# A change to a kernel

A Trainium2 kernel in Tile for eight cores. Each change is traced through the code before it is run; then its result is given, and at the end why.

## The inputs

From the reference program:

~~~python
kernel_name = 'mk_prb_d2_jaxref_r8_97765e'
~~~

The reference program's inputs, by name, type and shape, before any split over the cores:

~~~text
L0_attn_x: bfloat16 [4, 1024, 128]
L0_attn_wq: bfloat16 [128, 128]
L0_attn_aq: bfloat16 [16, 128]
L0_attn_bq: bfloat16 [128, 16]
L0_attn_wk: bfloat16 [128, 128]
L0_attn_ak: bfloat16 [16, 128]
L0_attn_bk: bfloat16 [128, 16]
L0_attn_wv: bfloat16 [128, 128]
L0_attn_av: bfloat16 [16, 128]
L0_attn_bv: bfloat16 [128, 16]
L0_attn_wo: bfloat16 [128, 128]
L0_attn_ao: bfloat16 [16, 128]
L0_attn_bo: bfloat16 [128, 16]
L0_ffn_Wr: bfloat16 [128, 8]
L0_ffn_W1: bfloat16 [8, 128, 512]
L0_ffn_W2: bfloat16 [8, 512, 128]
L0_ffn_W3: bfloat16 [8, 128, 512]
L1_attn_W: bfloat16 [768, 128]
L1_attn_b: bfloat16 [768]
L1_attn_Wd: bfloat16 [128, 256]
L1_ffn_gate_w: bfloat16 [128, 8]
L1_ffn_gate_b: bfloat16 [8]
L1_ffn_w1: bfloat16 [8, 128, 512]
L1_ffn_b1: bfloat16 [8, 512]
L1_ffn_w2: bfloat16 [8, 512, 128]
L1_ffn_b2: bfloat16 [8, 128]
~~~

## The kernel

This version passes the check below.

~~~python
import concourse.bass as bass
from concourse import mybir
from concourse.masks import make_identity
AF = mybir.ActivationFunctionType
ALU = mybir.AluOpType
BF = mybir.dt.bfloat16
F32 = mybir.dt.float32
U32 = mybir.dt.uint32
AX = mybir.AxisListType
ET = mybir.EngineType
GROUPS = [
    [(0, 0, 512)],
    [(1, 0, 448), (7, 448, 64)],
    [(2, 0, 384), (6, 384, 128)],
    [(3, 0, 320), (5, 320, 192)],
    [(4, 0, 256)],
]
def input_shard_spec():
    return {"L0_attn_x": (("core_a", "core_b"), None, None)}
def kernel(tc, ins, outs):
    nc = tc.nc
    V, S, G, T = nc.vector, nc.scalar, nc.gpsimd, nc.tensor
    with tc.sbuf_pool(name="cst", bufs=1) as cst, tc.sbuf_pool(name="wk", bufs=2) as wk:
        _body(tc, nc, V, S, G, T, cst, wk, ins, outs)
def _body(tc, nc, V, S, G, T, cst, wk, ins, outs):
    ins = {k: v[tuple(slice(None) for _ in v.shape)] for k, v in ins.items()}
    def sb(name, shape, dt=F32):
        return cst.tile(list(shape), dt, name=name)
    ld = nc.sync.dma_start
    x_all = sb("x_all", [128, 8, 128], BF)
    w4 = sb("w4", [128, 4, 128], BF)
    a4 = sb("a4", [16, 4, 128], BF)
    b4 = sb("b4", [128, 4, 16], BF)
    wr_b = sb("wr_b", [128, 2, 8], BF)
    W1 = sb("W1", [128, 8, 512], BF)
    W3 = sb("W3", [128, 8, 512], BF)
    W2 = sb("W2", [128, 8, 4, 128], BF)
    U1 = sb("U1", [128, 8, 512], BF)
    U2 = sb("U2", [128, 8, 4, 128], BF)
    x_src = ins["L0_attn_x"].rearrange("b (m h q c) d -> (b h) m q (c d)", h=2, q=16, c=4)
    for h in range(2):
        [nc.scalar, nc.sync][h].dma_start(out=x_all[:, 4 * h:4 * h + 4, :].rearrange("p c d -> p (c d)"), in_=x_src[h])
    def ld_w(i):
        n = "kqvo"[i]
        ld(out=w4[:, i, :], in_=ins["L0_attn_w" + n])
        ld(out=b4[:, i, :], in_=ins["L0_attn_b" + n])
        ld(out=a4[:, i, :], in_=ins["L0_attn_a" + n])
    def ld_e(W, n, lo, hi):
        ld(out=W[:, lo:hi], in_=ins["L0_ffn_" + n][lo:hi].rearrange("e d f -> d e f"))
    ld_w(0)
    ld_w(1)
    ld(out=wr_b[:, 0, :], in_=ins["L0_ffn_Wr"])
    ld_e(W1, "W1", 0, 2)
    ld_w(2)
    ld_e(W1, "W1", 2, 4)
    ld_e(W1, "W1", 4, 8)
    ld_w(3)
    ld_e(W3, "W3", 0, 4)
    ld(out=W2[:, 0:4], in_=ins["L0_ffn_W2"][0:4].rearrange("e (p b) d -> p e b d", b=4))
    ld(out=wr_b[:, 1, :], in_=ins["L1_ffn_gate_w"])
    wg = sb("wg", [128, 6, 128], BF)
    ld(out=wg[:], in_=ins["L1_attn_W"].rearrange("(k p) d -> p k d", p=128))
    wd = sb("wd", [128, 256], BF)
    ld(out=wd[:], in_=ins["L1_attn_Wd"])
    gb_b = sb("gb_b", [128, 8], BF)
    ld(out=gb_b[:], in_=ins["L1_ffn_gate_b"].unsqueeze(0).partition_broadcast(128).rearrange("p o e -> p (o e)"))
    b2_b = sb("b2_b", [16, 128], BF)
    for k in range(2):
        ld(out=b2_b[8 * k:8 * k + 8], in_=ins["L1_ffn_b2"])
    bg_b = sb("bg_b", [128, 6], BF)
    ld(out=bg_b[:], in_=ins["L1_attn_b"].rearrange("(k p) -> p k", p=128))
    b1_b = sb("b1_b", [128, 8, 4], BF)
    ld(out=b1_b[:], in_=ins["L1_ffn_b1"].rearrange("e (p b) -> p e b", b=4))
    ld_e(W3, "W3", 4, 8)
    ld(out=W2[:, 4:8], in_=ins["L0_ffn_W2"][4:8].rearrange("e (p b) d -> p e b d", b=4))
    vaug = sb("vaug", [128, 8, 4, 4, 32], BF)
    id_f = sb("id_f", [128, 128])
    make_identity(nc, id_f[:])
    id_b = sb("id_b", [128, 128], BF)
    G.tensor_copy(id_b[:], id_f[:])
    msk2 = sb("msk2", [128, 2, 64], BF)
    G.memset(msk2[:], 1.0)
    G.affine_select(out=msk2[:], in_=msk2[:], pattern=[[64, 2], [1, 64]], compare_op=ALU.is_ge, fill=0.0, base=0, channel_multiplier=-1)
    iota8 = sb("iota8", [128, 8])
    G.iota(iota8[:], pattern=[[1, 8]], base=0, channel_multiplier=0, allow_small_or_imprecise_dtypes=True)
    ones_f = sb("ones_f", [128, 1])
    G.memset(ones_f[:], 1.0)
    perm = sb("perm", [128, 2, 128], BF)
    kmask = sb("kmask", [128, 4])
    msk = sb("msk", [128, 1, 64], BF)
    C = sb("C", [128, 2, 17])
    den01 = sb("den01", [128, 2])
    dperm = sb("dperm", [128, 128])
    def ln_rs(mv, rs):
        V.tensor_scalar(out=rs, in0=mv, scalar1=1e-5, scalar2=None, op0=ALU.add)
        S.activation(rs, rs, AF.Ln)
        S.activation(rs, rs, AF.Exp, scale=-0.5)
    def ln_apply(eng, out, x, m, r):
        eng.tensor_scalar(out=out, in0=x, scalar1=m, scalar2=r, op0=ALU.subtract, op1=ALU.mult)
    def router(lg, x32, wr, name, bias=None, eps=False, use_tanh=False):
        l = sb(name + "l", [128, 4, 8])
        if bias is None:
            V.tensor_copy(l[:], lg[:])
        else:
            V.tensor_tensor(out=l[:], in0=lg[:], in1=bias.unsqueeze(1).broadcast_to([128, 4, 8]), op=ALU.add)
        mx = sb(name + "mx", [128, 4, 8])
        ix = sb(name + "ix", [128, 4, 8], U32)
        for c in range(4):
            V.max(out=mx[:, c, :], in_=l[:, c, :])
        ex = sb(name + "ex", [128, 4, 8])
        V.tensor_tensor(out=ex[:], in0=mx[:], in1=mx[:, :, 0:1].broadcast_to([128, 4, 8]), op=ALU.subtract)
        for c in range(4):
            V.max_index(out=ix[:, c, :], in_max=mx[:, c, :], in_values=l[:, c, :])
        ixf = sb(name + "ixf", [128, 4, 2])
        V.tensor_copy(ixf[:], ix[:, :, 0:2])
        cb = sb(name + "cb", [128, 4, 8])
        cb2 = sb(name + "cb2", [128, 4, 8])
        io = iota8[:].unsqueeze(1).broadcast_to([128, 4, 8])
        for k, t in ((0, cb), (1, cb2)):
            V.tensor_tensor(out=t[:], in0=io, in1=ixf[:, :, k:k + 1].broadcast_to([128, 4, 8]), op=ALU.is_equal)
        yield
        if use_tanh:
            S.activation(ex[:], ex[:], AF.Tanh, scale=0.5)
        else:
            S.activation(ex[:], ex[:], AF.Exp)
        yield
        if use_tanh:
            om = sb(name + "om", [128, 4, 8])
            V.tensor_scalar(out=om[:], in0=ex[:], scalar1=-1.0, scalar2=1.0, op0=ALU.mult, op1=ALU.add)
            V.reciprocal(om[:], om[:])
            V.scalar_tensor_tensor(out=ex[:], in0=ex[:], scalar=1.0, in1=om[:], op0=ALU.add, op1=ALU.mult)
        den = sb(name + "den", [128, 4, 1])
        V.tensor_tensor(out=den[:], in0=ex[:, :, 0:1], in1=ex[:, :, 1:2], op=ALU.add)
        if eps:
            sm = sb(name + "sm", [128, 4, 1])
            V.reduce_sum(out=sm[:], in_=ex[:], axis=AX.X)
            V.scalar_tensor_tensor(out=den[:], in0=sm[:], scalar=1e-9, in1=den[:], op0=ALU.mult, op1=ALU.add)
        V.reciprocal(den[:], den[:])
        w = sb(name + "w", [128, 4, 2])
        V.tensor_tensor(out=w[:], in0=ex[:, :, 0:2], in1=den[:].broadcast_to([128, 4, 2]), op=ALU.mult)
        for k, t in ((0, cb), (1, cb2)):
            V.tensor_tensor(out=t[:], in0=t[:], in1=w[:, :, k:k + 1].broadcast_to([128, 4, 8]), op=ALU.mult)
        V.tensor_tensor(out=cb[:], in0=cb[:], in1=cb2[:], op=ALU.add)
        yield cb
    cbd = nc.dram_tensor("cbd", [8, 512], F32)
    with tc.manual_schedule(engines={ET.Activation, ET.PE, ET.DVE, ET.Pool, ET.SP}):
        pid_v = V.partition_id()
        h_v = pid_v % 2
        h_t = T.partition_id() % 2
        V.reduce_sum(out=kmask[:], in_=id_f[:].rearrange("p (i j d) -> p j i d", j=4, d=8), axis=AX.XY)
        V.tensor_copy(msk[:], msk2[:, bass.ds(h_v, 1), :])
        for j in range(4):
            o = 16 * (j % 2) + 8
            G.memset(vaug[:, :, j, :, o:o + 8], 1.0)
            G.memset(vaug[:, :, j, :, 24 - o:40 - o], 0.0)
        G.memset(perm[:], 0.0)
        for k in range(2):
            G.tensor_copy(perm[:, k, :].rearrange("p (i jj r) -> p i jj r", jj=2, r=16)[:, :, :, 0:8], id_b[:].rearrange("p (i k jj d) -> p k i jj d", k=2, jj=2, d=8)[:, k])
        V.reduce_sum(out=den01[:, 0:1], in_=id_f[:].rearrange("p (a t r) -> p t a r", t=2, r=8)[:, 1], axis=AX.XY)
        V.tensor_scalar(out=den01[:, 1:2], in0=den01[:, 0:1], scalar1=-1.0, scalar2=1.0, op0=ALU.mult, op1=ALU.add)
        for t in range(2):
            G.tensor_copy(dperm[:].rearrange("p (a t r) -> p t a r", t=2, r=8)[:, t], id_f[:].rearrange("p (a t r) -> p t a r", t=2, r=8)[:, 1])
        S.preload_act_table_set("natural_log_exp_and_others")
        with tc.psum_pool(name="ps", bufs=1) as ps:
            def bank(name, shape=(128, 512), dt=F32):
                return ps.tile(list(shape), dt, name=name, tag="hg", bufs=2)
            p4 = tc.psum_pool(name="p4", bufs=1)
            p4t = p4.__enter__()
            def bank2(name, shape=(128, 512), dt=F32):
                return p1t.tile(list(shape), dt, name=name, tag="y", bufs=4)
            def banky(name, shape=(128, 512), dt=F32):
                return ps.tile(list(shape), dt, name=name, tag="yy")
            def bankc(name, shape=(128, 512), dt=F32):
                return ps.tile(list(shape), dt, name=name, tag="cy")
            wmt = [bankc("wm")]
            def warm(n):
                for _ in range(n):
                    T.matmul(wmt[0][:, 0:128], lhsT=id_b[:], rhs=id_b[:], start=True, stop=True)
            bT = sb("bT", [16, 4, 128], BF)
            WT = sb("WT", [128, 4, 128], BF)
            fold_t = []
            def fold_a(lo, hi, ev):
                bt = bank("bt", (16, 4, 128), BF)
                fold_t.append(bt)
                for i in range(lo, hi):
                    T.transpose(bt[:, i, :], b4[:, i, :], id_b[:])
                ev(bT[:, lo:hi], bt[:, lo:hi])
            def fold_b(lo, hi, ev):
                wt = bank("wt", (128, 4, 128))
                for i in range(lo, hi):
                    T.matmul(wt[:, i, :], lhsT=w4[:, i, :], rhs=id_b[:], start=True, stop=False)
                    T.matmul(wt[:, i, :], lhsT=a4[:, i, :], rhs=bT[:, i, :], start=False, stop=True)
                ev(WT[:, lo:hi], wt[:, lo:hi])
            def s_16th(o, i):
                S.activation(o, i, AF.Copy, scale=1.0 / 16)
            def v_16th(o, i):
                V.tensor_scalar(out=o, in0=i, scalar1=1.0 / 16, scalar2=None, op0=ALU.mult)
            st = sb("st", [128, 8, 6])
            mva = sb("mva", [128, 8, 2])
            rsa = sb("rsa", [128, 8, 1])
            nmr = sb("nmr", [128, 8, 1])
            xna = sb("xna", [128, 8, 128], BF)
            xaT = sb("xaT", [128, 2, 512], BF)
            warm(16)
            fold_a(0, 2, lambda o, i: None)
            for h in range(2):
                lo, hi = 4 * h, 4 * h + 4
                for c in range(lo, hi):
                    V.bn_stats(out=st[:, c, :], in_=x_all[:, c, :])
                for c in range(lo, hi):
                    V.bn_aggr(out=mva[:, c, :], in_=st[:, c, :])
                ln_rs(mva[:, lo:hi, 1:2], rsa[:, lo:hi])
                if h == 0:
                    s_16th(bT[:, 0:2], fold_t[0][:, 0:2])
            V.scalar_tensor_tensor(out=nmr[:, 0:2], in0=mva[:, 0:2, 0:1], scalar=-1.0, in1=rsa[:, 0:2], op0=ALU.mult, op1=ALU.mult)
            for c in range(2):
                S.activation(xna[:, c, :], x_all[:, c, :], AF.Identity, bias=nmr[:, c, :], scale=rsa[:, c, :])
            warm(3)
            fold_b(0, 2, S.copy)
            warm(14)
            S.preload_act_table_set("silu_and_others")
            for c in range(2, 8):
                ln_apply(V, xna[:, c, :], x_all[:, c, :], mva[:, c, 0:1], rsa[:, c, :])
            for h in range(2):
                pta = bank("pta", (128, 4, 128), BF)
                for c in range(4):
                    T.transpose(pta[:, c, :], xna[:, 4 * h + c, :], id_b[:])
                V.tensor_copy(xaT[:, h, :].rearrange("d (p c) -> d c p", c=4), pta[:])
                warm(3)
            xo16 = sb("xo16", [128, 512], BF)
            KT = sb("KT", [128, 1024], BF)
            KTm = sb("KTm", [128, 4, 1024], BF)
            def kview(t, h):
                return t.rearrange("d (m h r) -> d m h r", h=2, r=64)[:, :, h, :]
            pks = []
            for h in range(2):
                pk = bank("pk")
                T.matmul(pk[:], lhsT=WT[:, 0, :], rhs=xaT[:, h, :], start=True, stop=True)
                pks.append(pk[:].rearrange("d (m r) -> d m r", r=64))
            pq = banky("pq")
            T.matmul(pq[:].unsqueeze(1), lhsT=WT[:, 1, :], rhs=xaT[:, bass.ds(h_t, 1), :], start=True, stop=True)
            QT = sb("QT", [128, 512], BF)
            V.tensor_copy(xo16[:].unsqueeze(1), xaT[:, bass.ds(h_v, 1), :])
            xoc16 = sb("xoc16", [128, 4, 128], BF)
            V.tensor_copy(xoc16[:], xo16[:].rearrange("d (p c) -> d c p", c=4))
            xoc = xoc16[:].rearrange("d c p -> d (c p)")
            steps = [(j, gi) for j in range(4) for gi in range(5)]
            NS = len(steps)
            sct, Pt, cur = {}, {}, {}
            def bank_s(name):
                return p4t.tile([128, 2, 512], F32, name=name, tag="sc", bufs=2)
            def score(s, h):
                j, gi = steps[s]
                sc = bank_s("scr")
                for kb, off, n in GROUPS[gi]:
                    for k in range(2):
                        i = 2 * h + k
                        T.matmul(sc[:, k, off:off + n], lhsT=KTm[32 * i:32 * i + 32, j, 128 * kb:128 * kb + 128], rhs=QT[32 * i:32 * i + 32, 512 - n:512], start=True, stop=True)
                sct[(s, h)] = sc
            def expo(s, h):
                j, gi = steps[s]
                if h == 0:
                    Pt[(j, gi)] = wk.tile([128, 4, 512], BF, name="P", tag="P", bufs=5)
                P = Pt[(j, gi)]
                wid = GROUPS[gi][-1][1] + GROUPS[gi][-1][2]
                S.activation(P[:, 2 * h:2 * h + 2, 0:wid], sct.pop((s, h))[:, :, 0:wid], AF.Exp, bias=-25.0, scale=1.0 / 8.0 ** 0.5)
                if h:
                    eng = V if s == NS - 1 else G
                    for kb, off, n in GROUPS[gi]:
                        eng.tensor_tensor(out=P[:, :, off:off + 64], in0=P[:, :, off:off + 64], in1=msk[:].broadcast_to([128, 4, 64]), op=ALU.mult)
            cds = [sb("cd%d" % k, [128, 512]) for k in range(2)]
            def pv_group(q):
                j, gi = divmod(q, 5)
                P = Pt.pop((j, gi))
                first, last = gi == 0 and j % 2 == 0, gi == 4 and j % 2 == 1
                if first:
                    cur["ctx"] = bankc("ctx")
                ctx = cur["ctx"]
                for kb, off, n in GROUPS[gi]:
                    for i in range(4):
                        T.matmul(ctx[32 * i:32 * i + 32, 512 - n:512], lhsT=vaug[:, kb, j, i, :], rhs=P[:, i, off:off + n], start=first, stop=last, skip_group_check=True)
                if last and j == 1:
                    V.tensor_copy(cds[0][:], ctx[:])
            hts, acs, xcs, cBs = {}, {}, {}, {}
            def xc_load(e):
                cBs[e] = wk.tile([128, 512], F32, name="cB", tag="cB", bufs=2)
                nc.sync.dma_start(out=cBs[e][:], in_=cbd[e:e + 1, :].partition_broadcast(128).rearrange("p o l -> p (o l)"))
            def xc(e):
                xcs[e] = sb("xc%d" % e, [128, 512], BF)
                G.tensor_tensor(out=xcs[e][:], in0=xo32[:].rearrange("d c p -> d (c p)"), in1=cBs.pop(e)[:], op=ALU.mult)
                if e + 2 < 8:
                    xc_load(e + 2)
            def ffn_h(p):
                ph = bank_s("ph")
                for k in range(2):
                    e, f = divmod(2 * p + k, 4)
                    T.matmul(ph[:, k, :], lhsT=W1[:, e, f::4], rhs=xoc, start=True, stop=True)
                hts[p] = ph
            def ffn_silu(p):
                t = wk.tile([128, 2, 512], BF, name="si", tag="si", bufs=16)
                S.activation(t[:], hts[p][:], AF.Silu)
                hts[p] = t
            def ffn_pg(b):
                e, f = divmod(b, 4)
                pg = bank("pg")
                T.matmul(pg[:], lhsT=W3[:, e, f::4], rhs=xcs[e][:], start=True, stop=True)
                ac = wk.tile([128, 512], BF, name="ac", tag="ac", bufs=7)
                V.tensor_tensor(out=ac[:], in0=hts[b // 2][:, b % 2, :], in1=pg[:], op=ALU.mult)
                acs[b] = ac
            yl = []
            def ffn_x():
                yl.append(banky("yl", (128, 4, 128)))
                T.matmul(yl[0][:].rearrange("p c d -> p (c d)"), lhsT=id_b[:], rhs=x_own[:].rearrange("p c d -> p (c d)"), start=True, stop=False, skip_group_check=True)
            def ffn_y(b):
                e, f = divmod(b, 4)
                ac = acs.pop(b)
                for c in range(4):
                    T.matmul(yl[0][:, c, :], lhsT=ac[:, 128 * c:128 * c + 128], rhs=W2[:, e, f, :], start=False, stop=False, skip_group_check=True)
            def tail_proj(h, k, cn, last):
                for c in range(2):
                    T.matmul(yl[0][:, 2 * h + c, :], lhsT=cn[:, c, :], rhs=Wo[:, k, :], start=False, stop=last and h == 1 and c == 1, skip_group_check=True)
            x_own = sb("x_own", [128, 4, 128], BF)
            mvo = sb("mvo", [128, 4, 1])
            rso = sb("rso", [128, 4, 1])
            xn = sb("xn", [128, 4, 128])
            xo32 = sb("xo32", [128, 4, 128])
            wr = sb("wr", [128, 2, 8])
            WgT = sb("WgT", [128, 6, 128], BF)
            WdT = sb("WdT", [128, 2, 128], BF)
            Wo = sb("Wo", [128, 2, 128], BF)
            y_sb = sb("y_sb", [128, 4, 128])
            cns, st8 = [], {}
            def own():
                V.tensor_copy(x_own[:], x_all[:, bass.ds(4 * h_v, 4), :])
                V.tensor_copy(mvo[:], mva[:, bass.ds(4 * h_v, 4), 0:1])
                V.tensor_copy(rso[:], rsa[:, bass.ds(4 * h_v, 4), :])
                V.tensor_copy(wr[:, 0], wr_b[:, 0])
                for c in range(4):
                    ln_apply(V, xn[:, c, :], x_own[:, c, :], mvo[:, c, :], rso[:, c, :])
            def own_T():
                pt = bankc("pt", (128, 4, 128))
                for c in range(4):
                    T.transpose(pt[:, c, :], xn[:, c, :], id_f[:])
                V.tensor_copy(xo32[:], pt[:])
            def values(n):
                pv = bank("pv", (128, 4, 128))
                for k in range(4):
                    kb = 4 * n + k
                    for h in range(2):
                        T.matmul(pv[64 * h:64 * h + 64, k, :], lhsT=xaT[:, h, 64 * kb:64 * kb + 64], rhs=WT[:, 2, :], start=True, stop=True)
                pvr = pv[:].rearrange("p k (i j d) -> p k i j d", j=4, d=8)
                for j in range(4):
                    o = 16 * (j % 2)
                    V.tensor_copy(vaug[:, 4 * n:4 * n + 4, j, :, o:o + 8], pvr[:, :, :, j, :])
            def ktm(j):
                V.tensor_scalar(out=KTm[:, j, :], in0=KT[:], scalar1=kmask[:, j:j + 1], scalar2=None, op0=ALU.mult)
            def logits0(lo, hi):
                if lo == 0:
                    st8["lg"] = banky("lgt", (128, 4, 8))
                for c in range(lo, hi):
                    T.matmul(st8["lg"][:, c, :], lhsT=xo32[:, c, :], rhs=wr[:, 0, :], start=True, stop=True)
                if hi == 4:
                    st8["r"] = router(st8["lg"], xo32, wr[:, 0, :], "r0", use_tanh=True)
                    next(st8["r"])
            def load_u():
                for e in range(0, 8, 4):
                    ld(out=U1[:, e:e + 4], in_=ins["L1_ffn_w1"][e:e + 4].rearrange("e d f -> d e f"))
                    ld(out=U2[:, e:e + 4], in_=ins["L1_ffn_w2"][e:e + 4].rearrange("e (p b) d -> p e b d", b=4))
            def router_act():
                next(st8["r"])
            def router_end():
                st8["cb"] = next(st8["r"])
            def combine_bcast():
                cbT_p = bank("cbT_p", (8, 4, 128))
                for c in range(4):
                    T.transpose(cbT_p[:, c, :], st8["cb"][:, c, :], id_f[:])
                cbT0 = sb("cbT0", [8, 4, 128])
                V.tensor_copy(cbT0[:], cbT_p[:])
                nc.sync.dma_start(out=cbd[:, :], in_=cbT0[:].rearrange("e c p -> e (c p)"))
                for e in range(2):
                    xc_load(e)
            def l1_wg():
                wgp = bank("wgp", (128, 6, 128), BF)
                for k in range(6):
                    T.transpose(wgp[:, k, :], wg[:, k, :], id_b[:])
                V.tensor_copy(WgT[:], wgp[:])
            def l1_wd():
                wdp = bank("wdp", (128, 2, 128), BF)
                for k in range(2):
                    T.transpose(wdp[:, k, :], wd[:, 128 * k:128 * k + 128], id_b[:])
                V.tensor_scalar(out=WdT[:], in0=wdp[:], scalar1=0.5, scalar2=None, op0=ALU.mult)
            def out_weights():
                wop = bank("wop", (128, 2, 128))
                for k in range(2):
                    T.matmul(wop[:, k, :], lhsT=perm[:, k, :], rhs=WT[:, 3, :], start=True, stop=True)
                V.tensor_copy(Wo[:], wop[:])
            def norm_a(k):
                dt_ = bank("dt_", (128, 4, 8))
                for c in range(4):
                    T.matmul(dt_[:, c, :], lhsT=cds[k][:, c::4], rhs=id_f[:, 8::16], start=True, stop=True)
                rd = wk.tile([128, 4, 8], F32, name="rd", tag="rd")
                V.reciprocal(rd[:], dt_[:])
                st8["rd%d" % k] = dt_
                rdx = wk.tile([128, 4, 8, 16], F32, name="rdx", tag="f32", bufs=3)
                V.tensor_copy(rdx[:], rd[:].unsqueeze(3).broadcast_to([128, 4, 8, 16]))
                st8["rdx%d" % k] = rdx
            good = sb("good", [128, 32])
            big = sb("big", [128, 5])
            gok = sb("gok", [128, 5])
            gsum = sb("gsum", [128, 1])
            nok = sb("nok", [1, 1], mybir.dt.int32)
            def check_a():
                d = st8["rd0"][:].rearrange("p c e -> p (c e)")
                V.tensor_scalar(out=good[:], in0=d, scalar1=1e30, scalar2=None, op0=ALU.is_le)
                V.scalar_tensor_tensor(out=good[:], in0=d, scalar=1e-25, in1=good[:], op0=ALU.is_ge, op1=ALU.mult)
                V.reduce_sum(out=gok[:, 4:5], in_=good[:], axis=AX.X)
            def check_b():
                V.tensor_scalar(out=gok[:, 0:4], in0=big[:, 0:4], scalar1=1e25, scalar2=None, op0=ALU.is_le)
                V.reduce_sum(out=gsum[:], in_=gok[:], axis=AX.X)
                cnt = bank("cnt", (1, 1))
                T.matmul(cnt[:], lhsT=gsum[:], rhs=ones_f[:], start=True, stop=True)
                S.copy(nok[:], cnt[:])
            def check_c():
                st8["n_ok"] = nc.values_load(nok[:], min_val=0, max_val=8192)
            lnd, rbs, cnl = {}, {}, {}
            def last_ln(h):
                lnd[h] = wk.tile([128, 2, 128], F32, name="lnd", tag="f32", bufs=3)
                S.activation(lnd[h][:], cur["ctx"][:].rearrange("k (p c) -> k c p", c=4)[:, 2 * h:2 * h + 2], AF.Ln, scale=den01[:, 0:1], bias=den01[:, 1:2])
            def last_perm(h):
                rbs[h] = bank2("rbp", (128, 256))
                T.matmul(rbs[h][:], lhsT=dperm[:], rhs=lnd[h][:].rearrange("k c p -> k (c p)"), start=True, stop=True)
            def last_exp(h):
                r = wk.tile([128, 2, 128], F32, name="rbe", tag="uu", bufs=4)
                S.activation(r[:].rearrange("k c p -> k (c p)"), rbs[h][:], AF.Exp, scale=-1.0, accum_out=big[:, h:h + 1])
                rbs[h] = r
            def last_chk(h):
                j = wk.tile([128, 2, 128], F32, name="chk", tag="cB", bufs=2)
                S.activation(j[:], lnd[h][:], AF.Exp, bias=lnb[:], accum_out=big[:, 2 + h:3 + h])
            def last_cn(h):
                cnl[h] = sb("cnl%d" % h, [128, 2, 128], BF)
                V.tensor_tensor(out=cnl[h][:], in0=cur["ctx"][:].rearrange("k (p c) -> k c p", c=4)[:, 2 * h:2 * h + 2], in1=rbs[h][:], op=ALU.mult)
            def norm_rb(k):
                st8["rb"] = rb = bank("rb")
                for c in range(4):
                    T.matmul(rb[:, 128 * c:128 * c + 128], lhsT=st8["rdx%d" % k][:, c].rearrange("p a r -> p (a r)"), rhs=id_f[:], start=True, stop=True)
            def norm_b(k):
                norm_rb(k)
                rb = st8["rb"]
                cn = sb("cn%d" % len(cns), [128, 4, 128], BF)
                V.tensor_tensor(out=cn[:], in0=cds[k][:].rearrange("k (p c) -> k c p", c=4), in1=rb[:].rearrange("k (c p) -> k c p", c=4), op=ALU.mult)
                cns.append(cn)
            def l1_consts():
                G.tensor_scalar(out=bgh[:], in0=bg_b[:], scalar1=0.5, scalar2=None, op0=ALU.mult)
                G.tensor_scalar(out=bgp[:], in0=bg_b[:], scalar1=0.5, scalar2=None, op0=ALU.add)
                G.tensor_copy(gbf[:], gb_b[:])
                G.tensor_copy(wr[:, 1], wr_b[:, 1])
                G.tensor_copy(b1f[:], b1_b[:])
                G.memset(C[:], 1.0)
                G.memset(lnb[:], -11.512925464970229)
            lnb = sb("lnb", [128, 1])
            bgh = sb("bgh", [128, 6])
            bgp = sb("bgp", [128, 6])
            gbf = sb("gbf", [128, 8])
            b1f = sb("b1f", [128, 8, 4])
            def exact_attention():
                one = bass.ds
                def pt_(shape, name):
                    return wk.tile(list(shape), F32, name=name, tag="P", bufs=5)
                qt2 = sb("qt2", [128, 2, 4])
                G.iota(qt2[:], pattern=[[64, 2], [256, 4]], base=0, channel_multiplier=1, allow_small_or_imprecise_dtypes=True)
                G.tensor_scalar(out=qt2[64:128], in0=qt2[64:128], scalar1=64.0, scalar2=None, op0=ALU.add)
                qt = sb("qt", [128, 4])
                V.tensor_copy(qt[:].unsqueeze(1), qt2[:, one(h_v, 1), :])
                kt = pt_([128, 1024], "kt")
                G.iota(kt[:], pattern=[[1, 1024]], base=0, channel_multiplier=0, allow_small_or_imprecise_dtypes=True)
                qk2 = pt_([128, 2, 512], "qk2")
                G.iota(qk2[:], pattern=[[64, 2], [128, 8], [1, 64]], base=0, channel_multiplier=-1, allow_small_or_imprecise_dtypes=True)
                qk = wk.tile([128, 512], F32, name="qk", tag="cB", bufs=2)
                V.tensor_copy(qk[:].unsqueeze(1), qk2[:, one(h_v, 1), :])
                kb128 = sb("kb128", [128, 8])
                V.tensor_scalar(out=kb128[:], in0=iota8[:], scalar1=128.0, scalar2=None, op0=ALU.mult)
                mx = sb("mx", [128, 4, 4, 4])
                mxf = mx[:].rearrange("q c j i -> q (c j) i")
                ma = pt_([128, 1024], "ma")
                ss = pt_([128, 1024], "ss")
                Qc = wk.tile([128, 128], BF, name="Qc", tag="ac", bufs=7)
                Kc = wk.tile([128, 1024], BF, name="Kc", tag="uu", bufs=4)
                with tc.For_i(0, 16) as qj:
                    qc, j = qj // 4, qj % 4
                    V.tensor_copy(Qc[:], QT[:, one(qc * 128, 128)])
                    V.tensor_copy(Kc[:].unsqueeze(1), KTm[:, one(j, 1), :])
                    V.tensor_scalar(out=ma[:], in0=kt[:], scalar1=qt[:, one(qc, 1)], scalar2=-1e30, op0=ALU.is_gt, op1=ALU.mult)
                    for i in range(4):
                        for n in range(2):
                            sq = bank("sq")
                            T.matmul(sq[:], lhsT=Qc[32 * i:32 * i + 32, :], rhs=Kc[32 * i:32 * i + 32, 512 * n:512 * n + 512], start=True, stop=True)
                            V.tensor_tensor(out=ss[:, 512 * n:512 * n + 512], in0=sq[:], in1=ma[:, 512 * n:512 * n + 512], op=ALU.add)
                        V.reduce_max(out=mxf[:, one(qj, 1), i:i + 1], in_=ss[:].unsqueeze(1), axis=AX.X)
                pcs = sb("pcs", [128, 3, 4, 4, 4], BF)
                for t in range(3):
                    V.tensor_scalar(out=pcs[:, t], in0=mx[:], scalar1=-1.0, scalar2=None, op0=ALU.mult)
                    if t < 2:
                        V.tensor_tensor(out=mx[:], in0=mx[:], in1=pcs[:, t], op=ALU.add)
                zz = wk.tile([128, 128], BF, name="zz", tag="ac", bufs=7)
                V.memset(zz[:], 0.0)
                Z = wk.tile([128, 4, 128], BF, name="Z", tag="ac", bufs=7)
                q2 = wk.tile([128, 512], BF, name="q2", tag="ac", bufs=7)
                k2 = wk.tile([128, 1024], BF, name="k2", tag="uu", bufs=4)
                ecd = pt_([128, 2, 512], "ecd")
                V.memset(ecd[:], 0.0)
                kk = wk.tile([128, 128], BF, name="kk", tag="ac", bufs=7)
                vv = wk.tile([128, 4, 32], BF, name="vv", tag="ac", bufs=7)
                keep = sb("keep", [128, 4])
                V.tensor_scalar(out=keep[:], in0=kmask[:], scalar1=-1.0, scalar2=1.0, op0=ALU.mult, op1=ALU.add)
                P = wk.tile([128, 4, 512], BF, name="P", tag="P", bufs=5)
                se = wk.tile([128, 512], F32, name="se", tag="f32", bufs=3)
                mk = wk.tile([128, 1, 512], BF, name="mk", tag="ac", bufs=7)
                with tc.For_i(0, 4) as j:
                    jn = (j + 1) % 4
                    V.memset(Z[:], 0.0)
                    for t in range(3):
                        V.tensor_copy(Z[:].rearrange("q c (i g d) -> q c g i d", g=4, d=8)[:, :, one(jn, 1), :, t], pcs[:, t, :, one(j, 1), :])
                    pz_ = bank("pz_")
                    for c in range(4):
                        T.matmul(pz_[:, 128 * c:128 * c + 128], lhsT=Z[:, c, :], rhs=id_b[:], start=True, stop=True)
                    V.scalar_tensor_tensor(out=q2[:], in0=QT[:], scalar=keep[:, one(jn, 1)], in1=pz_[:], op0=ALU.mult, op1=ALU.add)
                    V.tensor_scalar(out=k2[:].unsqueeze(1), in0=KTm[:, one(j, 1), :], scalar1=kmask[:, one(jn, 1)], scalar2=None, op0=ALU.add)
                    ctx = bankc("ectx")
                    T.matmul(ctx[:], lhsT=zz[:], rhs=QT[:], start=True, stop=False, skip_group_check=True)
                    with tc.For_i(0, 8) as kb:
                        V.tensor_scalar(out=mk[:, 0, :], in0=qk[:], scalar1=kb128[:, one(kb, 1)], scalar2=None, op0=ALU.is_ge)
                        V.tensor_copy(kk[:], k2[:, one(kb * 128, 128)])
                        V.tensor_copy(vv[:].unsqueeze(1).unsqueeze(1), vaug[:, one(kb, 1), one(j, 1), :, :])
                        for i in range(4):
                            sc = bank("esc")
                            T.matmul(sc[:], lhsT=kk[32 * i:32 * i + 32, :], rhs=q2[32 * i:32 * i + 32, :], start=True, stop=True)
                            V.tensor_scalar(out=se[:], in0=sc[:], scalar1=0.0, scalar2=None, op0=ALU.min)
                            S.activation(P[:, i, :], se[:], AF.Exp, scale=1.0 / 8.0 ** 0.5)
                        V.tensor_tensor(out=P[:], in0=P[:], in1=mk[:].broadcast_to([128, 4, 512]), op=ALU.mult)
                        for i in range(4):
                            T.matmul(ctx[32 * i:32 * i + 32, :], lhsT=vv[:, i, :], rhs=P[:, i, :], start=False, stop=False, skip_group_check=True)
                    V.tensor_tensor(out=ecd[:, one(j // 2, 1), :], in0=ecd[:, one(j // 2, 1), :], in1=ctx[:].unsqueeze(1), op=ALU.add)
                for k in range(2):
                    V.tensor_copy(cds[k][:], ecd[:, k, :])
                    norm_a(k)
                    norm_b(k)
                yo = bank("yo", (128, 4, 128))
                for k in range(2):
                    for c in range(4):
                        T.matmul(yo[:, c, :], lhsT=cns[1 + k][:, c, :], rhs=Wo[:, k, :], start=k == 0 and c == 0, stop=k == 1 and c == 3, skip_group_check=True)
                V.tensor_tensor(out=yl[0][:], in0=yo[:], in1=y_sb[:], op=ALU.add)
                ln2_stats()
            ng, ny = 0, 0
            def pg(n):
                nonlocal ng
                for _ in range(n):
                    if ng < 32:
                        ffn_pg(ng)
                        ng += 1
            def ys_(n, lag=3):
                nonlocal ny
                for _ in range(n):
                    if ny < ng - lag:
                        ffn_y(ny)
                        ny += 1
            def keys():
                V.tensor_copy(kview(KT[:], 0), pks[0])
                V.tensor_copy(kview(KT[:], 1), pks[1])
            def v_copy(o, i):
                V.tensor_copy(o, i)
            fill0 = {
                0: [own],
                1: [keys, own_T],
                2: [lambda: fold_a(2, 3, v_16th)],
                3: [lambda: logits0(0, 2)],
                4: [lambda: logits0(2, 4)],
                5: [lambda: fold_b(2, 3, v_copy)],
                6: [router_act],
                7: [router_end, lambda: values(0)],
                8: [lambda: values(1)],
                9: [combine_bcast, lambda: ktm(0)],
                10: [lambda: fold_a(3, 4, v_16th), lambda: ktm(1)],
                11: [lambda: fold_b(3, 4, v_copy), l1_wd],
                12: [out_weights, l1_consts, lambda: ktm(2)],
                13: [l1_wg, lambda: xc(0), lambda: ktm(3)],
                14: [ffn_x],
                15: [lambda: wmt.__setitem__(0, bankc("wm2")), lambda: warm(12), lambda: xc(1), load_u],
            }
            V.tensor_copy(QT[:], pq[:])
            ffn_h(0)
            ffn_h(1)
            for p in range(16):
                ffn_silu(p)
                if p + 2 < 16:
                    ffn_h(p + 2)
                else:
                    score(0, p - 14)
                for f in fill0.get(p, []):
                    f()
            S.preload_act_table_set("exp_and_others")
            fill1 = {
                16: [lambda: norm_a(0), check_a],
                17: [lambda: norm_b(0)],
            }
            XC = {0: 2, 2: 3, 4: 4, 6: 5, 8: 6, 10: 7}
            PG = [2] + [1 + s % 2 for s in range(1, 16)] + [0, 1, 2, 1]
            for s in range(NS):
                expo(s, 0)
                if s + 1 < NS:
                    score(s + 1, 0)
                if s > 1:
                    pv_group(s - 2)
                else:
                    warm(6)
                expo(s, 1)
                if s + 1 < NS:
                    score(s + 1, 1)
                pg(PG[s])
                ys_(2)
                if s in XC:
                    xc(XC[s])
                for f in fill1.get(s, []):
                    f()
                if s == 18:
                    wmt[0] = bank("wm0")
                    warm(8)
            pv_group(18)
            p4.__exit__(None, None, None)
            p1 = tc.psum_pool(name="p1", bufs=1)
            p1t = p1.__enter__()
            x1 = sb("x1", [128, 4, 128])
            st1 = sb("st1", [128, 4, 6])
            mv1 = sb("mv1", [128, 4, 2])
            rs1 = sb("rs1", [128, 4, 1])
            xn1 = sb("xn1", [128, 4, 128])
            def ln2_copy(h):
                S.copy(x1[:, 2 * h:2 * h + 2, :], yl[0][:, 2 * h:2 * h + 2, :])
            def ln2_bn(h):
                for c in range(2):
                    V.bn_stats(out=st1[:, 2 * h + c, :], in_=yl[0][:, 2 * h + c, :])
            def ln2_var():
                for c in range(4):
                    V.bn_aggr(out=mv1[:, c, :], in_=st1[:, c, :])
                V.tensor_scalar(out=rs1[:], in0=mv1[:, :, 1:2], scalar1=1e-5, scalar2=None, op0=ALU.add)
            def ln2_rs():
                S.activation(rs1[:], rs1[:], AF.Ln)
                S.activation(rs1[:], rs1[:], AF.Exp, scale=-0.5)
            def ln2_stats():
                for h in range(2):
                    ln2_copy(h)
                    ln2_bn(h)
                ln2_var()
                ln2_rs()
            S.preload_act_table_set("natural_log_exp_and_others")
            pv_group(19)
            last_ln(0)
            last_ln(1)
            last_chk(0)
            pg(2)
            last_perm(0)
            last_perm(1)
            pg(32)
            last_exp(0)
            last_exp(1)
            pg(32)
            ys_(32, 0)
            S.copy(y_sb[:], yl[0][:])
            for h in range(2):
                tail_proj(h, 0, cns[0][:, 2 * h:2 * h + 2, :], False)
            last_cn(0)
            tail_proj(0, 1, cnl[0], True)
            last_cn(1)
            tail_proj(1, 1, cnl[1], True)
            last_chk(1)
            check_b()
            for h in range(2):
                ln2_bn(h)
            for h in range(2):
                ln2_copy(h)
            ln2_var()
            wmt[0] = bankc("wm1")
            warm(16)
            check_c()
            ln2_rs()
            with tc.If(st8["n_ok"] < 4608):
                exact_attention()
            S.preload_act_table_set("gelu_and_others")
            wmt[0] = bankc("wm2")
            warm(14)
            pt1 = [bank("pt1", (128, 2, 128)) for _ in range(2)]
            for c in range(4):
                ln_apply(G if c == 3 else V, xn1[:, c, :], (x1[:, c, :] if c == 3 else yl[0][:, c, :]), mv1[:, c, 0:1], rs1[:, c, :])
            for c in range(4):
                T.transpose(pt1[c // 2][:, c % 2, :], xn1[:, c, :], id_f[:])
            warm(6)
            xp16 = sb("xp16", [128, 4, 128], BF)
            xp32 = sb("xp32", [128, 4, 128])
            V.tensor_copy(xp16[:, 0:2], pt1[0][:])
            S.copy(xp16[:, 2:4], pt1[1][:])
            for k in range(2):
                V.tensor_copy(xp32[:, 2 * k:2 * k + 2], pt1[k][:])
            xpl = xp16[:].rearrange("d c p -> d p c")
            xpc = xp16[:].rearrange("d c p -> d (c p)")
            phs, accs, ys = {}, {}, {}
            def l1_ph(b):
                e, f = divmod(b, 4)
                ph = (banky if b % 3 == 2 else bank)("ph")
                T.matmul(ph[:], lhsT=U1[:, e, f::4], rhs=xpc, start=True, stop=True)
                phs[b] = ph
            def l1_act(b):
                e, f = divmod(b, 4)
                ac = wk.tile([128, 512], BF, name="ac", tag="ac", bufs=7)
                S.activation(ac[:], phs.pop(b)[:], AF.Gelu, bias=b1f[:, e, f:f + 1])
                accs[b] = ac
            def l1_y(b):
                e, f = divmod(b, 4)
                if f == 0:
                    ys[e] = bank2("y", (128, 4, 128))
                y = ys[e]
                ac = accs.pop(b)
                for c in range(4):
                    T.matmul(y[:, c, :], lhsT=ac[:, 128 * c:128 * c + 128], rhs=U2[:, e, f, :], start=f == 0 and c == 0, stop=f == 3 and c == 3, skip_group_check=True)
                if f == 3 and e > 0:
                    l1_comb(e)
            def l1_comb(e):
                y = ys[e]
                for c in range(4):
                    V.scalar_tensor_tensor(out=(ob if e == 7 else x1)[:, c, :], in0=y[:, c, :], scalar=l1["cb"][:, c, e:e + 1], in1=x1[:, c, :], op0=ALU.mult, op1=ALU.add)
            Ft = sb("Ft", [128, 2, 512])
            Ut = sb("Ut", [128, 2, 512])
            gts = [(g, k) for k in (2, 0, 1) for g in range(2)]
            zt, sgs = {}, {}
            def gate_mm(n):
                g, k = gts[n]
                z = (bank, bank, banky, bank2, bank2, bank2)[n]("z")
                T.matmul(z[:], lhsT=WgT[:, 2 * k + g, :], rhs=xpl, start=True, stop=True)
                zt[n] = z
            def gate_act(n):
                g, k = gts[n]
                t = wk.tile([128, 512], F32, name="t", tag="uu" if k == 1 else "f32", bufs=4 if k == 1 else 3)
                S.activation(t[:], zt[n][:], AF.Tanh, bias=bgh[:, 2 * k + g:2 * k + g + 1], scale=0.5)
                zt[n] = (zt[n], t)
                if k == 0:
                    G.tensor_scalar(out=Ft[:, g, :], in0=t[:], scalar1=0.5, scalar2=0.5, op0=ALU.mult, op1=ALU.add)
                if k == 2:
                    sg = wk.tile([128, 512], F32, name="sg", tag="cB", bufs=2)
                    G.tensor_scalar(out=sg[:], in0=t[:], scalar1=0.5, scalar2=0.5, op0=ALU.mult, op1=ALU.add)
                    V.scalar_tensor_tensor(out=sg[:], in0=zt[n][0][:], scalar=bgp[:, 4 + g:5 + g], in1=sg[:], op0=ALU.add, op1=ALU.max)
                    sgs[g] = sg
                if k == 1:
                    V.scalar_tensor_tensor(out=Ut[:, g, :], in0=t[:], scalar=1.0, in1=sgs[g][:], op0=ALU.add, op1=ALU.mult)
            Fs = sb("Fs", [128, 2, 8])
            ex = sb("ex", [128, 2, 2, 8])
            Fr = Ft[:].rearrange("p g (m r) -> p g m r", r=64)
            hl = sb("hl", [128, 2, 512])
            exg = sb("exg", [128, 8, 32])
            seq = sb("seq", [128, 2, 2, 8, 2])
            car = sb("car", [128, 2, 8])
            hb = KT[:].rearrange("p (g t) -> p g t", g=2)
            cbT = sb("cbT", [16, 4, 128], BF)
            ob = sb("ob", [128, 4, 128], BF)
            l1 = {}
            def logits1(lo, hi):
                if lo == 0:
                    l1["lg"] = bank2("lg1", (128, 4, 8))
                for c in range(lo, hi):
                    T.matmul(l1["lg"][:, c, :], lhsT=xp32[:, c, :], rhs=wr[:, 1, :], start=True, stop=True)
            def route_a():
                l1["r"] = router(l1["lg"], xp32, wr[:, 1, :], "r1", bias=gbf[:], eps=True, use_tanh=True)
                next(l1["r"])
            def route_b():
                next(l1["r"])
                l1["cb"] = next(l1["r"])
            def prods():
                G.tensor_copy(Fs[:], Ft[:, :, 0::64])
                pt_ = wk.tile([128, 2, 8, 32], F32, name="prd", tag="uu", bufs=4)
                G.tensor_tensor(out=pt_[:], in0=Fr[:, :, :, 0:32], in1=Fr[:, :, :, 32:64], op=ALU.mult)
                G.memset(Ft[:, :, 0::64], 0.0)
                w = 16
                while w:
                    o = pt_[:, :, :, 0:w] if w > 1 else ex[:, 1].unsqueeze(3)
                    G.tensor_tensor(out=o, in0=pt_[:, :, :, 0:w], in1=pt_[:, :, :, w:2 * w], op=ALU.mult)
                    w //= 2
            def scan(out, g):
                V.tensor_tensor_scan(out=out[:, g, :], data0=Ft[:, g, :], data1=Ut[:, g, :], initial=0.0, op0=ALU.mult, op1=ALU.add)
            def local(g):
                scan(hl, g)
                if g == 1:
                    V.tensor_copy(ex[:, 0], hl[:, :, 63::64])
            def carries():
                pr = exg[:].rearrange("p (b h) f -> p b h f", h=2)[:, bass.ds(pid_v // 2, 1)]
                V.tensor_copy(seq[:].rearrange("p a g m h -> p h (a g m)"), pr.rearrange("p b h f -> p (b h) f"))
                for g in range(2):
                    V.tensor_tensor_scan(out=C[:, g, 1:17], data0=seq[:, 1, g].rearrange("p m h -> p (m h)"), data1=seq[:, 0, g].rearrange("p m h -> p (m h)"), initial=1.0, op0=ALU.mult, op1=ALU.add)
                V.tensor_tensor(out=car[:].unsqueeze(3), in0=C[:, :, 0:16].rearrange("p g (m h) -> p g m h", h=2)[:, :, :, bass.ds(h_v, 1)], in1=Fs[:].unsqueeze(3), op=ALU.mult)
                V.tensor_tensor(out=Ut[:, :, 0::64], in0=Ut[:, :, 0::64], in1=car[:], op=ALU.add)
            def comb_T():
                cp = sb("cp", [128, 4, 16], BF)
                V.tensor_copy(cp[:, :, 0:8], l1["cb"][:])
                V.tensor_tensor(out=cp[:, :, 8:16], in0=l1["cb"][:], in1=cp[:, :, 0:8], op=ALU.subtract)
                l1["cp"] = cp
            def comb_T2():
                cp = l1["cp"]
                cbp = bankc("cbp", (16, 4, 128), BF)
                for c in range(4):
                    T.transpose(cbp[:, c, :], cp[:, c, :], id_b[:])
                V.tensor_copy(cbT[:], cbp[:])
            def gru_out(n):
                if n == 0:
                    l1["pz"] = bankc("pz", (128, 4, 128))
                    for c in range(4):
                        T.matmul(l1["pz"][:, c, :], lhsT=cbT[:, c, :], rhs=b2_b[:], start=c == 0, stop=False, skip_group_check=True)
                    return
                for c in (2 * n - 2, 2 * n - 1):
                    for g in range(2):
                        T.matmul(l1["pz"][:, c, :], lhsT=hb[:, g, c::4], rhs=WdT[:, g, :], start=False, stop=c == 3 and g == 1, skip_group_check=True)
                if n == 2:
                    V.tensor_tensor(out=x1[:], in0=x1[:], in1=l1["pz"][:], op=ALU.add)
            for n in range(3):
                gate_mm(n)
            logits1(0, 4)
            for n in range(3, 6):
                gate_mm(n)
            for n in range(6):
                gate_act(n)
                if n == 1:
                    route_a()
                if n == 3:
                    prods()
                if n >= 3:
                    l1_ph(n - 3)
                warm(6 if n < 2 else 2)
            route_b()
            local(0)
            comb_T()
            local(1)
            fill2 = {
                7: [comb_T2, lambda: l1_comb(0)],
                15: [carries],
                16: [lambda: scan(hb, 0)],
                18: [lambda: scan(hb, 1)],
            }
            for b in range(32):
                l1_act(b)
                for f in fill2.get(b, []):
                    f()
                if b == 1:
                    with tc.collective(replica_groups=[list(range(8))], shared_outs=[exg[:]], sems=1) as cc:
                        (recv,) = cc.sems
                        cc.remote_dma_broadcast_einops(exg[:], ex[:].rearrange("p a g m -> p (a g m)"), remote_sem=recv, repeat="R p f -> S p R f")
                        cc.wait_inc(recv, 16, acquire=[exg[:]])
                if b + 3 < 32:
                    l1_ph(b + 3)
                if b >= 1:
                    l1_y(b - 1)
                if b >= 23 and b < 26:
                    gru_out(b - 23)
            l1_y(31)
            og = W1
            with tc.collective(replica_groups=[list(range(8))], shared_outs=[og[:]], sems=1) as cc:
                (recv,) = cc.sems
                cc.remote_dma_broadcast_einops(og[:], ob[:].rearrange("p c d -> p (c d)"), remote_sem=recv, repeat="R p f -> S p R f")
                cc.wait_inc(recv, 16, acquire=[og[:]])
            ov = outs[0].rearrange("b (m h q c) d -> b h m q (c d)", h=2, q=16, c=4)
            for r in range(8):
                [nc.sync, nc.scalar, nc.gpsimd][(0, 2, 1, 0, 1, 2, 0, 1)[r]].dma_start(out=ov[r // 2, r % 2], in_=og[:, r, :])
            p1.__exit__(None, None, None)
~~~

## The check

Each version is built for the chip and then run in the instruction-level simulator with its race detector on. The run must end, and the outputs must be finite and agree with the reference within bounds. A version can fail by a data race, a semaphore race, a deadlock, NaN or inf, wrong values, a read of memory that it has not written, or a refusal by the build. The simulator fills memory that was never written with NaN and refuses most reads of bytes that still belong to an earlier tile. Tile gives a tile its slot at its first write; tiles of one tag take their slots in the order in which the code first writes them, while other ready work may be reordered; a deadlock over slots is found when the kernel is built. The race detector takes semaphore waits and drains, with what follows from them, as order. Queue order serves between TensorE's matmuls and transposes, except in the row-tile case below; on another engine it does not order a compute instruction's write after an earlier compute instruction's read, whatever the distance. It also counts as data races, when nothing orders them, two engines on one PSUM bank and 32-partition quadrant, reads included; two matmuls from different row tiles of one tiling mode into one bank and quadrant; and two Pool instructions in which different Q7 cores both read or both write the same 16 partitions, the cores being counted from each operand's start partition. A wait on an engine's compute instruction covers its earlier compute instructions. Most reads of SBUF or PSUM bytes last written under another tensor's name are refused, padding included.

## Change 1, to the kernel above

~~~diff
--- before.py
+++ after.py
@@ -313,9 +313,8 @@
                 T.matmul(yl[0][:].rearrange("p c d -> p (c d)"), lhsT=id_b[:], rhs=x_own[:].rearrange("p c d -> p (c d)"), start=True, stop=False, skip_group_check=True)
             def ffn_y(b):
                 e, f = divmod(b, 4)
-                ac = acs.pop(b)
-                for c in range(4):
-                    T.matmul(yl[0][:, c, :], lhsT=ac[:, 128 * c:128 * c + 128], rhs=W2[:, e, f, :], start=False, stop=False, skip_group_check=True)
+                for c in range(4):
+                    T.matmul(yl[0][:, c, :], lhsT=acs[b][:, 128 * c:128 * c + 128], rhs=W2[:, e, f, :], start=False, stop=False, skip_group_check=True)
             def tail_proj(h, k, cn, last):
                 for c in range(2):
                     T.matmul(yl[0][:, 2 * h + c, :], lhsT=cn[:, c, :], rhs=Wo[:, k, :], start=False, stop=last and h == 1 and c == 1, skip_group_check=True)
@@ -443,8 +442,9 @@
                 st8["rb"] = rb = bank("rb")
                 for c in range(4):
                     T.matmul(rb[:, 128 * c:128 * c + 128], lhsT=st8["rdx%d" % k][:, c].rearrange("p a r -> p (a r)"), rhs=id_f[:], start=True, stop=True)
-            def norm_b(k):
-                norm_rb(k)
+            def norm_b(k, rb_done=False):
+                if not rb_done:
+                    norm_rb(k)
                 rb = st8["rb"]
                 cn = sb("cn%d" % len(cns), [128, 4, 128], BF)
                 V.tensor_tensor(out=cn[:], in0=cds[k][:].rearrange("k (p c) -> k c p", c=4), in1=rb[:].rearrange("k (c p) -> k c p", c=4), op=ALU.mult)
@@ -464,6 +464,12 @@
             b1f = sb("b1f", [128, 8, 4])
             def exact_attention():
                 one = bass.ds
+                yq = bank("yq", (128, 4, 128))
+                for b in range(st8["ny"], 32):
+                    e, f = divmod(b, 4)
+                    for c in range(4):
+                        T.matmul(yq[:, c, :], lhsT=acs[b][:, 128 * c:128 * c + 128], rhs=W2[:, e, f, :], start=b == st8["ny"] and c == 0, stop=b == 31 and c == 3, skip_group_check=True)
+                V.tensor_tensor(out=y_sb[:], in0=y_sb[:], in1=yq[:], op=ALU.add)
                 def pt_(shape, name):
                     return wk.tile(list(shape), F32, name=name, tag="P", bufs=5)
                 qt2 = sb("qt2", [128, 2, 4])
@@ -598,9 +604,13 @@
                 for f in fill0.get(p, []):
                     f()
             S.preload_act_table_set("exp_and_others")
+            def snapshot():
+                st8["ny"] = ny
+                V.tensor_copy(y_sb[:], yl[0][:])
             fill1 = {
                 16: [lambda: norm_a(0), check_a],
-                17: [lambda: norm_b(0)],
+                18: [lambda: norm_rb(0)],
+                19: [lambda: norm_b(0, True), snapshot],
             }
             XC = {0: 2, 2: 3, 4: 4, 6: 5, 8: 6, 10: 7}
             PG = [2] + [1 + s % 2 for s in range(1, 16)] + [0, 1, 2, 1]
@@ -657,6 +667,7 @@
             last_ln(1)
             last_chk(0)
             pg(2)
+            ys_(2, 2)
             last_perm(0)
             last_perm(1)
             pg(32)
@@ -664,7 +675,6 @@
             last_exp(1)
             pg(32)
             ys_(32, 0)
-            S.copy(y_sb[:], yl[0][:])
             for h in range(2):
                 tail_proj(h, 0, cns[0][:, 2 * h:2 * h + 2, :], False)
             last_cn(0)
@@ -682,7 +692,7 @@
             warm(16)
             check_c()
             ln2_rs()
-            with tc.If(st8["n_ok"] < 4608):
+            with tc.If(st8["n_ok"] < 9000):
                 exact_attention()
             S.preload_act_table_set("gelu_and_others")
             wmt[0] = bankc("wm2")
~~~

### Trace

1. The hunks, in order.
 - `ffn_y` no longer pops `acs[b]`, so the dictionary keeps every `ac` tile (tag "ac", bufs=7).
 - `norm_b` gains `rb_done`, which skips `norm_rb`.
 - `exact_attention` starts with a bank `yq` (tag "hg", bufs=2), matmuls over `acs[b]` for b from `st8["ny"]` to 31, and an add into `y_sb`.
 - `snapshot` records `ny` and copies `yl[0]` to `y_sb`. `norm_rb(0)` goes to s=18, `norm_b(0, True)` and `snapshot` to s=19.
 - `ys_(2, 2)` is added after `pg(2)`. `S.copy(y_sb[:], yl[0][:])` is removed.
 - The `If` threshold goes from 4608 to 9000.

2. The threshold. `good` is [128,32], so `gok[:,4]` is at most 32, and `gok[:,0:4]` adds at most 4. That is 36 per partition and 4608 in all. `n_ok` has max_val 8192, so `n_ok < 9000` holds on every core. The branch body, skipped before on good data, now runs on all eight cores. Its values and orders count now. All cores take it, so the later collectives still meet.

3. What is `ny` at the snapshot? With PG = 2, then 2,1,2,1,…, then 0,1,2,1, `ng` after s=0,1,2,3 is 2,4,5,7. It is 14 at s=8, 25 at s=15, 25 at s=16, 26 at s=17, 28 at s=18 and 29 at s=19. With lag 3 and at most two per step, `ny` is 0,1,2,4 for s=0..3, 11 at s=8, 22 at s=15, 22, 23, 25, and 26 at s=19. The snapshot comes after `ys_(2)` in that step, so `st8["ny"]` = 26 and `yl[0]` holds x_own plus blocks 0..25.

4. Do the sums agree? In the branch `yq` takes b = 26..31 and is added to `y_sb`. That gives x_own plus all 32 blocks, which is what the removed copy held. `yl[0][:]` was fully written by `ffn_x`, so the snapshot reads only written bytes. `y_sb` has no other reader outside the branch. The value agrees.

5. `yq` flags. start is true only for b=26, c=0, which clears the bits of the bank over four quadrants. Columns c=1..3 of b=26 then find clear bits and overwrite; b=27..31 accumulate. The Trainium skill's PSUM page states this rule for groups on disjoint columns with one first flag. The add has one PSUM input, `yq`, and one SBUF input, which VectorE allows.

6. Are `acs[26..31]` still whole in the branch? There are six tiles on seven slots. At s=19 the live ones are 26, 27, 28; `pg(2)` makes 29 and 30, `pg(32)` makes 31. No other "ac" tile is first written before the `If`. The last reader of each is now the `yq` matmul, so each release follows it. Six live tiles fit.

7. Inside the branch more "ac" tiles follow: `Qc`, then `zz`, `Z`, `q2`, `mk`, `kk`, `vv`. `Qc` can take the seventh slot; the others come after the `yq` matmuls and after the `Qc` loop. If each release stands where the last accessor is, slots are plentiful. If tiles of the outer scope were given back only after the `If`, six of seven slots would stay held and the build would find no slot. The printed lines show only that a release depends on all accessors; those accessors end at the top of the branch. Nothing printed makes the release later, so this stays a risk and not a finding.

8. Can the longer-held `rb` deadlock the "hg" pair? At s=18, `pg(2)` uses both banks in turn, each freed by its DVE product. `norm_rb(0)` takes one. `wm0` takes the other and is done after `warm(8)`. At s=19 `pg(1)` needs a bank before `norm_b(0, True)` frees `rb` on DVE. The free pool holds the `wm0` bank, whose only accessors are on TensorE, so `pg` takes that one and its DVE product does not wait for `norm_b`. A strict rotation would have closed a cycle; allocation from a free pool does not.

9. `rdx0` (tag "f32", bufs=3) now lives from s=16 to s=18. The next "f32" tiles are the two `lnd`, written after the loop. `cns[0]` is appended at s=19, before `tail_proj(h, 0, cns[0]…)`. In the branch `norm_b(k)` calls `norm_rb` as before and appends `cns[1]`, `cns[2]`, which is what `cns[1 + k]` reads.

10. `ys_(2, 2)`: `ng` is 31, so `ny` goes 26→28. These matmuls write `yl[0]` while DVE may be reading it for the snapshot. Tile tracks the WAR on one tensor and bank, so TensorE waits for the copy. The copy waits only for block 25, earlier in TensorE's queue. There is no cycle. `ys_(32, 0)` then does 28..31.

11. The branch body now running. `qt2` is written by `G.iota` over 128 partitions, then `qt2[64:128]` is read and written in place from start partition 64, so other Q7 cores handle those rows. Is it ordered? The access history gives RAW and WAW on the same tile, for which Tile emits a wait on the iota. That wait is what the Trainium skill's GPSIMD page asks for.

12. Row tiles in the branch: each `sq` and `esc` is one matmul into its bank, evacuated by DVE before the slot returns, so no two row tiles write one bank unordered. `ectx` uses K=128 with column tiles only.

13. Branch values. `k2` adds 1 on the `kmask[:, jn]` rows where `KTm` of j is zero. `q2` carries the three bf16 pieces of minus the row maximum there, so scores become s − max. `min` at 0, Exp, mask, then `vaug` with its ones column follow. Both Exp and Ln lie in the preloaded set. The positions in `qt` match column 64m + r. `yl[0]` gets `yo` + `y_sb`, then `ln2_stats` renews `x1`, `mv1`, `rs1`. The numbers should agree.

14. Weighing. No certain fault was met. The riskiest new access is the read of `acs[26..31]` inside the `If`; `for b in range(st8["ny"], 32)` with `ny` = 26 against bufs=7 closes its contents, and the slot release inside the branch is the remaining doubt, which would show as a deadlock at build. The forecast is a pass, with the forced branch as the main uncertainty.

Verdict before the run: it passes the check (chance of passing: 64 in 100).

### Result

The version deadlocked.

~~~text
concourse.bass_interp.DeadlockException: Deadlock detected!
Tile Z_1467 (needed by I-1479, BassTileLoopBlock from kernel.py::524) is waiting for a slot of tag 'ac' of pool 'wk' (bufs=7); all of that tag's slots are held by ac_1185, ac_1189, ac_1227, ac_1266, ac_1270, ac_1286, zz_1465.
If the tiles on a line above must be live at the same time, raise bufs= for their tag or give some of them another tag.
Core 0, ins I-1541, InstTensorCopy from kernel.py::550 deadlocked waiting for instruction I-1540, InstTensorTensor from kernel.py::548 to complete in instruction I-1541
Core 0, ins I-1541, InstTensorCopy from kernel.py::550 deadlocked waiting for instruction I-1479, BassTileLoopBlock from kernel.py::524 to start in instruction I-1541
Core 0, ins I-1543, InstMatmult from kernel.py::399 deadlocked waiting for instruction I-1541, InstTensorCopy from kernel.py::550 to complete in instruction I-1543
Core 0, ins I-1543, InstMatmult from kernel.py::399 deadlocked waiting for instruction I-1496, InstMatmult from kernel.py::531 to start in instruction I-1543
Core 0, ins I-1543, InstMatmult from kernel.py::399 deadlocked waiting for instruction I-1532, InstMatmult from kernel.py::542 to start in instruction I-1543
Core 0, ins I-1543, InstMatmult from kernel.py::399 deadlocked waiting for instruction I-1479, BassTileLoopBlock from kernel.py::524 to start in instruction I-1543
Core 0, ins I-1544, InstMatmult from kernel.py::399 deadlocked waiting for instruction I-1541, InstTensorCopy from kernel.py::550 to complete in instruction I-1544
Core 0, ins I-1544, InstMatmult from kernel.py::399 deadlocked waiting for instruction I-1496, InstMatmult from kernel.py::531 to start in instruction I-1544
Core 0, ins I-1544, InstMatmult from kernel.py::399 deadlocked waiting for instruction I-1543, InstMatmult from kernel.py::399 to start in instruction I-1544
Core 0, ins I-1544, InstMatmult from kernel.py::399 deadlocked waiting for instruction I-1
~~~

## Trying a fix

Step 7 named this as its remaining risk. The six numbered `ac_` tiles are likely blocks 26 to 31, held past the `yq` reads; `zz_1465` is the seventh, so `Z_1467`, needed by the loop at 524, finds none. The branch's tiles need other slots: the 16 idle "si" ones.

~~~diff
--- before.py
+++ after.py
@@ -490,5 +490,5 @@
                 ma = pt_([128, 1024], "ma")
                 ss = pt_([128, 1024], "ss")
-                Qc = wk.tile([128, 128], BF, name="Qc", tag="ac", bufs=7)
+                Qc = wk.tile([128, 128], BF, name="Qc", tag="si", bufs=16)
                 Kc = wk.tile([128, 1024], BF, name="Kc", tag="uu", bufs=4)
                 with tc.For_i(0, 16) as qj:
@@ -508,18 +508,18 @@
                     if t < 2:
                         V.tensor_tensor(out=mx[:], in0=mx[:], in1=pcs[:, t], op=ALU.add)
-                zz = wk.tile([128, 128], BF, name="zz", tag="ac", bufs=7)
+                zz = wk.tile([128, 128], BF, name="zz", tag="si", bufs=16)
                 V.memset(zz[:], 0.0)
-                Z = wk.tile([128, 4, 128], BF, name="Z", tag="ac", bufs=7)
-                q2 = wk.tile([128, 512], BF, name="q2", tag="ac", bufs=7)
+                Z = wk.tile([128, 4, 128], BF, name="Z", tag="si", bufs=16)
+                q2 = wk.tile([128, 512], BF, name="q2", tag="si", bufs=16)
                 k2 = wk.tile([128, 1024], BF, name="k2", tag="uu", bufs=4)
                 ecd = pt_([128, 2, 512], "ecd")
                 V.memset(ecd[:], 0.0)
-                kk = wk.tile([128, 128], BF, name="kk", tag="ac", bufs=7)
-                vv = wk.tile([128, 4, 32], BF, name="vv", tag="ac", bufs=7)
+                kk = wk.tile([128, 128], BF, name="kk", tag="si", bufs=16)
+                vv = wk.tile([128, 4, 32], BF, name="vv", tag="si", bufs=16)
                 keep = sb("keep", [128, 4])
                 V.tensor_scalar(out=keep[:], in0=kmask[:], scalar1=-1.0, scalar2=1.0, op0=ALU.mult, op1=ALU.add)
                 P = wk.tile([128, 4, 512], BF, name="P", tag="P", bufs=5)
                 se = wk.tile([128, 512], F32, name="se", tag="f32", bufs=3)
-                mk = wk.tile([128, 1, 512], BF, name="mk", tag="ac", bufs=7)
+                mk = wk.tile([128, 1, 512], BF, name="mk", tag="si", bufs=16)
                 with tc.For_i(0, 4) as j:
                     jn = (j + 1) % 4
~~~

The last "si" tiles are read by `pg(32)`, before the `If`, so all 16 slots are free for seven branch tiles, each at most 1 KiB in a 2 KiB slot. No space is added, and "ac" keeps six held tiles of seven. The other tags hold nothing extra across the branch. The remaining risk is a race or wrong values in the branch, which the deadlock hid and which now runs on every core. Chance of passing: 82 in 100.

The patched version passed the check.

The run confirms that the shortage of "ac" slots was the fault and that the branch, which now runs on every core, is free of reported races and gives values within bounds; the patched version was not run on a chip. The patch cures the fault for the check and gives up no part of the change. The move of `Qc` was not tested alone: `Qc` and then `zz` had fitted the seventh slot.

## Why change 1 failed

The rule that decides the case: a tile written outside the `If` and read in it keeps its slot through the arm. The message shows the effect, since six tiles are still held long after the `yq` reads in the code. The release point is printed nowhere. In the first kernel `ffn_y` popped and last read every `ac` before the `If`, so the arm had all seven slots.

On a chip. The build stops while the instructions are being ordered, so no program exists and nothing reaches a chip.

The trace in hindsight. Step 7 went wrong. It wrote out the very failure, "six of seven slots would stay held and the build would find no slot", and then left it as a mere risk with "Nothing printed makes the release later". That each release stands right after the `yq` matmuls was assumed, and the count was never made: six outer tiles plus `zz`, `Z`, `q2`, `kk`, `vv`, `mk` are 12 against `bufs=7`.

Step 6's "Six live tiles fit" holds only up to the `If`. Step 14 repeated the doubt but still forecast a pass at 64. The recounts in steps 2 and 3 (4608, `ng` = 29, `ny` = 26) stand, as does 28 after `ys_(2, 2)`. Step 8's finding that the "hg" pair does not deadlock is borne out by the pass of the patched version, as is the agreement of values that step 13 expected of the branch.

To carry over. When a change makes a conditional block read tiles written before it, count those tiles as holding their slots through the whole block, and add every tile of the same tag that the block keeps live before comparing with `bufs`.
